# A change to a kernel

A Trainium2 kernel in raw Bass. Each change is traced through the code before it is run; then its result is given, and at the end why.

## The inputs

The reference program's inputs, by name, type and shape:

~~~text
L0_attn_x: float32 [2, 1024, 128]
L0_attn_qkv_w: float32 [384, 128]
L0_attn_qkv_b: float32 [384]
L0_attn_out_w: float32 [128, 128]
L0_attn_out_b: float32 [128]
L0_ffn_ln1_weight: float32 [128]
L0_ffn_ln1_bias: float32 [128]
L0_ffn_ln2_weight: float32 [128]
L0_ffn_ln2_bias: float32 [128]
L0_ffn_qkv_weight: float32 [256, 128]
L0_ffn_proj_weight: float32 [128, 128]
L0_ffn_router_weight: float32 [128, 8]
L0_ffn_moe_w1: float32 [8, 128, 512]
L0_ffn_moe_w2: float32 [8, 512, 128]
~~~

## The kernel

This version passes the check below. Parts that the changes do not touch are left out, as marked.

~~~python
from contextlib import ExitStack
import concourse.bass as bass
from concourse import mybir
F32 = mybir.dt.float32
BF16 = mybir.dt.bfloat16
U32 = mybir.dt.uint32
ALU = mybir.AluOpType
ACT = mybir.ActivationFunctionType
AX = mybir.AxisListType
P = 128
S = 2
N = 1024
D = 128
H = 16
DH = D // H
NB = N // P
NT = S * NB
HALF = N // 2
QUARTER = N // 4
RING = 3
WIDE_RING = 7
TURN_COLS = 32
GROUP = 4
KEPT = 2 * GROUP
SCALE = float(DH) ** -0.5
PARTS = 3
PRODUCTS = PARTS * PARTS * DH
ROW_ALIBI = PRODUCTS
ROW_MAX = ROW_ALIBI + 3 * NB
K_MAX = ROW_MAX
K_EXP = ROW_MAX + PARTS
SLOTS = 4
SAVED = (48, 16, 16, 48)
FIRST = 3
PIECE_BANK = (6, 0, 1, 5, 1, 2, 7, 0)
V_BANK = (2, 7, 6, 0)
TURN_BANK = (4, 5, 3, 4)
W_BANK, LATE_BANK, LAST_BANK = 3, 1, 2
TC = 4
UNITS_C = H // 2
UNITS = NT // TC * UNITS_C
PAIRS_C = UNITS_C // 2
PAIRS = UNITS // 2
HALVES = 2 * UNITS
SPANS = ((0, 4), (4, 4), (8, 4), (12, 2), (14, 2))
BANDS = len(SPANS)
LAST = BANDS - 1
PER_S = 2
FOURS = 24
SMALL = 3
EXPERTS = 8
TOP = 2
CAP = 640
CT = CAP // P
F = 512
FT = F // P
KV = 8
QKV = 256
EPS = 1e-5
LAST_BANKS = (6, 7, 2, 3, 4)
XW = D + 2
TO = D
WEIGHT = D + 1
SMALL_DMAS = 9
WEIGHT_DMAS = 4
FILLS = EXPERTS + TOP * NT // 8
SCATTERS = 2
LAST_GROUPS = ((0, 2), (2, 4), (4, 8), (8, 12), (12, 14), (14, 16))
(RECIP_A, RECIP_B, TURN, PROJECT, HID, STATS0, ROOT0, X1, L1, T1, QKV_MM, SCORE, EXP2, MIX, ATT_T, PROJECT2, HID2,
 STATS2, ROOT2, X2, T2, LOGITS, LESS_MAX, EXP_LOGITS, ROUTE_A, ROUTE_B, RANK, SLOT, SCATTER0, SCATTER1, SCATTER2,
 SCATTER3) = range(32)
STAGES = SCATTER3 + 1
ENTRIES = (PROJECT, T1, QKV_MM, ATT_T, PROJECT2, T2, LOGITS, RANK)
FIRST_AT = {RECIP_A: 3, RECIP_B: 4, TURN: 5, PROJECT: 6, HID: 6, STATS0: 6, ROOT0: 7, X1: 7, L1: 9, T1: 10, QKV_MM: 11,
            SCORE: 11, EXP2: 11, MIX: 11, ATT_T: 11, PROJECT2: 12, HID2: 12, STATS2: 12, ROOT2: 13, X2: 13, T2: 15,
            LOGITS: 16, LESS_MAX: 16, EXP_LOGITS: 17, ROUTE_A: 17, ROUTE_B: 18, RANK: 19, SLOT: 19, SCATTER0: 20,
            SCATTER1: 21, SCATTER2: 22, SCATTER3: 23}
AT = (
    FIRST_AT,
    FIRST_AT,
    {RECIP_A: 3, RECIP_B: 4, TURN: 5, PROJECT: 6, HID: 6, STATS0: 6, ROOT0: 7, X1: 7, L1: 9, T1: 10, QKV_MM: 11,
     SCORE: 11.5, EXP2: 12.25, MIX: 12.5, ATT_T: 13.5, PROJECT2: 14, HID2: 14, STATS2: 14.25, ROOT2: 14.25, X2: 14.5,
     T2: 15.5},
    {RECIP_A: 3, TURN: 3, PROJECT: 4.5, HID: 4.75, STATS0: 4.75, ROOT0: 4.75, X1: 5.25, L1: 6, T1: 6.75, QKV_MM: 7,
     SCORE: 7.25, EXP2: 7.5, MIX: 7.75},
)
TAIL_FIRST = ((LOGITS, 2), (ATT_T, 3))
TAIL = TAIL_FIRST + ((LESS_MAX, 2), (EXP_LOGITS, 2), (PROJECT2, 3), (ROUTE_A, 2), (HID2, 3), (STATS2, 3), (ROOT2, 3),
                     (ROUTE_B, 2), (X2, 3), (RANK, 2), (T2, 3), (RECIP_A, 4), (TURN, 4), (SLOT, 2), (PROJECT, 4),
                     (LOGITS, 3), (HID, 4), (STATS0, 4), (ROOT0, 4), (LESS_MAX, 3), (EXP_LOGITS, 3), (X1, 4),
                     (SCATTER0, 2), (SCATTER1, 2), (ROUTE_A, 3), (L1, 4), (T1, 4), (QKV_MM, 4), (ROUTE_B, 3),
                     (SCATTER2, 2), (SCORE, 4), (RANK, 3), (SCATTER3, 2), (EXP2, 4), (MIX, 4), (ATT_T, 4), (PROJECT2, 4),
                     (SLOT, 3), (HID2, 4), (STATS2, 4), (SCATTER0, 3), (ROOT2, 4), (X2, 4), (T2, 4), (SCATTER1, 3),
                     (LOGITS, 4), (LESS_MAX, 4), (EXP_LOGITS, 4), (ROUTE_A, 4), (ROUTE_B, 4), (RANK, 4), (SLOT, 4),
                     (SCATTER0, 4), (SCATTER1, 4))
def units_of(c):
    return UNITS_C * SPANS[c][1] // TC
def first_unit(c):
    return sum(units_of(k) for k in range(c))
def entries(stage, c):
    return SPANS[c][1] // 2 if stage == QKV_MM else 1
def hooks(half, places=range(4)):
    for place in places:
        for c in range(LAST):
            at = half + place / 4 - 2 * first_unit(c + 1)
            for stage in range(STAGES):
                if AT[c].get(stage, HALVES) == at:
                    yield stage, c
def ring_places():
    exps, late, n, wide = {}, {}, 0, 0
    for half in range(HALVES):
        if half == HALVES - 4:
            wide = n
        for place in range(4):
            for stage, c in hooks(half, (place,)):
                if stage in ENTRIES:
                    late[stage, c] = n
                    n += entries(stage, c)
            if place < 2:
                first = GROUP * (half % 2) + 2 * place
                for j in range(first, first + 2):
                    for e in range(2):
                        exps[half // 2, j, e] = n
                        n += 1
    for stage, c in TAIL:
        if stage in ENTRIES:
            late[stage, c] = n
            n += entries(stage, c)
    return exps, late, wide
EXP_PLACE, LATE_PLACE, WIDE = ring_places()
def ring_of(n):
    return n % RING if n < WIDE else (n - WIDE + RING) % WIDE_RING
def heads_in(m):
    return 4 if m >= FOURS else 2
def head_of(m, e):
    n = heads_in(m)
    u = m % (H // n)
    return 2 * n * (u // 2) + 2 * e + u % 2
def first_block(m):
    return NB // 2 + NB // 4 * ((m - FOURS) // SLOTS) if m >= FOURS else NB // 2 * (m // UNITS_C % 2)
def blocks_in(m):
    return NB // heads_in(m)
TABLES = 2
def loads_of(m):
    if m < FOURS:
        return 5 - 4 * (m == 0) + (m % UNITS_C < SLOTS)
    return (10, 10, 9, 9, 5, 5, 5, 5)[m - FOURS]
def loads_by(m):
    return sum(loads_of(k) for k in range(m % SLOTS, m + 1, SLOTS))
def body(nc, t):
    with ExitStack() as ctx:
        def sb(name, shape, dt=F32):
            return ctx.enter_context(nc.sbuf_tensor(name, shape, dt))
        def sem(name):
            return ctx.enter_context(nc.semaphore(name))
        ps = ctx.enter_context(nc.psum_tensor("ps", [P, 8, 512], F32))
# ... lines 157 to 162 left out
        before, ones = sb("before", [P, P], BF16), sb("ones", [P, P], BF16)
        expert_rank, expert_base = sb("expert_rank", [P, TC * EXPERTS]), sb("expert_base", [P, TC * EXPERTS])
        to_row = sb("to_row", [P, TOP, NT])
        zeros, blank = sb("zeros", [P, 8 * D]), sb("blank", [P, CT, XW])
# ... lines 167 to 172 left out
        k_late = sb("k_late", [P, H // 2, N], BF16)
        parts = k_late[:, 0:6, :].rearrange("p a n -> p (a n)").rearrange("p (y i n) -> p y i n", y=4, i=PARTS)
        v_all = sb("v_all", [P, S * H, NB, DH])
        q_stacks = sb("q_stacks", [K_EXP, SLOTS, N], BF16)
        k_stacks = sb("k_stacks", [K_EXP, SLOTS, 2, N], BF16)
        slope_eye = sb("slope_eye", [P, H, P], BF16)
        v_unit = sb("v_unit", [P, SLOTS, NB, 4, 32])
        distance = sb("distance", [P, P], BF16)
        row_max, max_rest = sb("row_max", [P, 2, NB]), sb("max_rest", [P, 2, NB])
        max_parts, max_turned = sb("max_parts", [P, 2, TURN_COLS], BF16), sb("max_turned", [P, 2, TURN_COLS], BF16)
        no_bits = sb("no_bits", [P, NB])
        probs = sb("probs", [P, KEPT, N])
        out_t = sb("out_t", [P, 2, QUARTER])
        qkv = sb("qkv", [P, NT, QKV])
        x_t = qkv[:, 0:8, :].rearrange("p a n -> p (a n)")
        proj = qkv[:, 8:12, :].rearrange("p (b a) n -> p b (a n)", b=2)
        rest = qkv[:, 12:16, :].rearrange("p (b a) n -> p b (a n)", b=2)
        got = qkv
        heads = sb("heads", [P, 2, 2, 2, QUARTER])
        proj_rest = heads[:].rearrange("p b q k n -> p (b q) (k n)")
        turned = sb("turned", [P, 2, TC * P])
        moved = sb("moved", [P, 2, TC * P])
        hid = sb("hid", [P, 2, TC, D])
        l1 = sb("l1", [P, 2, TC, D])
        prod_mix = sb("prod_mix", [P, 2, TC, 2, D])
        prod, mix = prod_mix[:, 0], prod_mix[:, 1]
        row_of = [sb(f"row_of{k}", [P, NT, XW]) for k in range(TOP)]
        stats = sb("stats", [P, TC, 6])
        mv = [sb(f"mv{i}", [P, NT, 2]) for i in range(3)]
        last_stats = sb("last_stats", [P, NT, 6])
        var_eps = [sb(f"var_eps{i}", [P, NT]) for i in range(4)]
        rstd = [sb(f"rstd{i}", [P, NT]) for i in range(4)]
        shift, normed_var = sb("shift", [P, NT]), sb("normed_var", [P, NT])
        sc, sc_e, sc_p = sb("sc", [P, TC, 2, H]), sb("sc_e", [P, TC, 2, H]), sb("sc_p", [P, TC, 2, H])
        sc_max, sc_sum = sb("sc_max", [P, TC, H]), sb("sc_sum", [P, TC, H])
        logit_in, logit = sb("logit_in", [P, TC, EXPERTS]), sb("logit", [P, TC, EXPERTS])
        lexp, lprob, rest2, cand = (sb(n, [P, TC, EXPERTS]) for n in ("lexp", "lprob", "rest2", "cand"))
        lmax, lsum, best, top_sum = (sb(n, [P, TC]) for n in ("lmax", "lsum", "best", "top_sum"))
        top = [sb(f"top{k}", [P, TC]) for k in range(TOP)]
        hots = sb("hots", [P, TOP, TC * EXPERTS])
        hot = [hots[:, k, :].rearrange("p (a e) -> p a e", e=EXPERTS) for k in range(TOP)]
        hot_any = sb("hot_any", [P, NT, EXPERTS], BF16)
        rank, slot_of, fits = (sb(n, [P, TC * EXPERTS]) for n in ("rank", "slot_of", "fits"))
        picked, slot_f = sb("picked", [P, TOP, TC * EXPERTS]), sb("slot_f", [P, TOP, TC])
        slot_u = [sb(f"slot_u{c}", [P, TOP, w], U32) for c, (_, w) in enumerate(SPANS)]
        minus_half, eps_column, root_of_eps = sb("minus_half", [P, TC]), sb("eps_column", [P, 1]), sb("root_of_eps", [P, 1])
        flat = probs[:].rearrange("p a n -> p (a n)")
        act_t = [flat[:, u * FT * CAP:(u + 1) * FT * CAP].rearrange("p (f n) -> p f n", f=FT) for u in range(2)]
        first_x = 2 * FT * CAP
        x_in = [flat[:, first_x + u * CT * XW:first_x + (u + 1) * CT * XW].rearrange("p (a w) -> p a w", a=CT)
                for u in range(2)]
        first_x_t = first_x + 2 * CT * XW
        x_in_t = [flat[:, first_x_t + u * CAP:first_x_t + (u + 1) * CAP] for u in range(2)]
        y_out = [prod_mix[:, u].rearrange("p b t d -> p (b t d)")[:, 0:CAP].rearrange("p (a d) -> p a d", a=CT)
                 for u in range(2)]
# ... lines 228 to 233 left out
        ld_columns, bq_ready, b_added = sem("ld_columns"), sem("bq_ready"), sem("b_added")
# ... lines 235 to 254 left out
        den_inverse, heads_kept, hid_ready, hid2_ready = (
            sem("den_inverse"), sem("heads_kept"), sem("hid_ready"), sem("hid2_ready"))
# ... lines 257 to 261 left out
        sc_ready, sc_exp, att_ready = sem("sc_ready"), sem("sc_exp"), sem("att_ready")
        rows_ready, base_ready = sem("rows_ready"), sem("base_ready")
        logit_less_max, exp_ready, hot_ready, slots_ready = (
            sem("logit_less_max"), sem("exp_ready"), sem("hot_ready"), sem("slots_ready"))
# ... lines 266 to 278 left out
        E_ = EXPERTS
        block = ctx.enter_context(nc.Block())
        def width(c):
            return SPANS[c][1]
        def tiles(c):
            return range(SPANS[c][0], SPANS[c][0] + width(c))
        def chunk(c):
            return slice(SPANS[c][0], SPANS[c][0] + width(c))
        def rows_of(a, c):
            return a[:, chunk(c), :].rearrange("p a d -> p (a d)")
        def inverses_by(c):
            return sum(width(k) // 2 for k in range(c + 1))
        def keys(m, e):
            if m < FOURS:
                return k_stacks[:, m % SLOTS, e, :]
            k = 4 * (m % SLOTS) + e
            return k_late[:, k, :] if k < H // 2 else k_stacks[:, (k - H // 2) // 2, k % 2, :]
        def queries(m, e):
            n = N // heads_in(m)
            return q_stacks[:, m % SLOTS, n * e:n * (e + 1)]
        def max_pair(k):
            first_bank = RING + 2 * (k % 2)
            return ps[:, first_bank:first_bank + 2, :]
        ps_o = ps[:, 7, 0:QUARTER]
        def turn_of(m):
            return m // SLOTS + 1
        def piece(y):
            s, k = y // 4, y % 4
            return s, (0, 1, 1, 0)[k], (0, 0, 1, 1)[k]
        def late_piece(y):
            return proj[:, 1, :] if y == FIRST else proj_rest[:, y - FIRST - 1, :]
        def first_copies(y, e):
            c, half = piece(y)[1:]
            rows = slice(DH * head_of(0, e), DH * head_of(0, e) + DH)
            for i in range(PARTS):
                to = slice(PARTS * DH * i, PARTS * DH * (i + 1))
                if c == 0:
                    yield (q_stacks[to, 0, HALF * e:HALF * (e + 1)],
                           parts[rows, y, i, :].unsqueeze(1).broadcast_to([DH, PARTS, HALF]))
                else:
                    yield k_stacks[to, 0, e, HALF * half:HALF * (half + 1)], parts[rows, y, :, :]
        def fetch_group(eng, g):
            lo, hi = LAST_GROUPS[g]
            eng.dma_start(got[:, lo:hi, :], yt.rearrange("(a p k) d -> p a (k d)", p=P, k=TOP)[:, lo:hi, :]
                          ).then_inc(fetched[g], 16)
        def shared(g):
            return LAST_GROUPS[g][1] - LAST_GROUPS[g][0] < TC and g > 1
        def each_expert(eng, body):
            body(0, 0)
            with eng.Fori(0, (E_ - 4) // 2) as turn:
                for u in (1, 2):
                    body(turn * 2 + u, u % 2)
            for e in range(E_ - 3, E_):
                body(e, e % 2)
        def has(e, ahead):
            return not isinstance(e, int) or e + ahead < E_
        @block.sync
        def _(sp):
# ... lines 337 to 347 left out
            def first_stack(y):
                sp.wait_ge(q3_ready, y + 1)
                for out, src in first_copies(y, 1):
                    sp.dma_start(out, src).then_inc(loaded_direct, 16)
            def stack_of_four(m, rows):
                k = m % SLOTS
                if k < 2:
                    return k_late[rows, 4 * k:4 * (k + 1), :]
                return k_stacks[rows, 2 * (k - 2):2 * (k - 1), :, :].rearrange("r k e n -> r (k e) n")
# ... lines 357 to 389 left out
            def load_max(m):
                b = m % 2
                sp.wait_ge(max_swapped, m + 1)
                sp.dma_start(max_dram[b], max_turned[:, b, :]).then_inc(max_saved[b], 16)
                sp.wait_ge(max_saved[b], 16 * (m // 2) + 16)
                sp.dma_start(q_stacks[ROW_MAX:K_EXP, m % SLOTS, :].rearrange("a (i b r) -> a i b r", i=NB, b=4),
                             max_dram[b].rearrange("(b a i) r -> a i b r", b=4, a=4)[0:PARTS]
                             ).then_inc(max_loaded[m % SLOTS], 16)
            def send_out(p):
                sp.wait_ge(o_kept, p + 1)
                sp.dma_start(out_dram[p].rearrange("r a n -> a r n"), out_t[:, p % 2, :]).then_inc(out_sent[p % 2], 16)
# ... lines 401 to 442 left out
            def load_w(e, u):
                one = bass.ds(e, 1)
                sp.dma_start(w1[u][:], t["w1"][one].rearrange("o h f -> (o h) f")).then_inc(w_loaded[u], 16)
                sp.dma_start(w2[u][:], t["w2"][one].rearrange("o (a p) h -> p (o a) h", p=P)).then_inc(w_loaded[u], 16)
            def load_x(e, u):
                sp.dma_start(x_in[u], xd.rearrange("(e a p) w -> e p a w", a=CT, p=P)[bass.ds(e, 1)]
                             .rearrange("o p a w -> (o p) a w")).then_inc(x_loaded[u], 16)
# ... lines 450 to 452 left out
            def body(e, u):
                if has(e, 2):
                    sp.wait_ge(e_kept, e + 1)
                    load_x(e + 2, u)
                    sp.wait_ge(y_full, e + 1)
                    load_w(e + 2, u)
# ... lines 459 to 471 left out
        def _(pool):
# ... lines 473 to 493 left out
            for y in range(3):
                pool.wait_ge(q3_ready, y + 1)
                for out, src in first_copies(y, 0):
                    pool.dma_start(out, src).then_inc(first_loaded, 16)
            def split_rest(y):
                s, c, half = piece(y)
# ... lines 500 to 519 left out
            def copy_v(m):
                slot, r, first, n = m % SLOTS, m % 2, m // (2 * UNITS_C) * H + head_of(m, 0), heads_in(m)
                pool.tensor_copy(v_unit[:, slot, :, 0:n, DH * r:DH * (r + 1)],
                                 v_all[:, first:first + 2 * n - 1:2, :, :].rearrange("p e j d -> p j e d")
                                 ).then_inc(v_copied, 1)
            def split_max(m):
                b = m % 2
                src, rst, out = row_max[:, b, :], max_rest[:, b, :], max_parts[:, b, :]
                pool.wait_ge(mx_used, NB * m + NB)
                if m >= 2:
                    pool.wait_ge(max_swapped, m - 1)
                pool.tensor_tensor(out[:, 0:NB], src, no_bits[:], ALU.add).then_inc(split, 1)
                pool.wait_ge(split, 3 * m + 1)
                pool.tensor_tensor(rst, src, out[:, 0:NB], ALU.subtract).then_inc(split, 1)
                pool.wait_ge(split, 3 * m + 2)
                pool.tensor_tensor(out[:, NB:2 * NB], rst, no_bits[:], ALU.add).then_inc(split, 1)
                pool.wait_ge(split, 3 * m + 3)
                pool.tensor_tensor(out[:, 2 * NB:3 * NB], rst, out[:, NB:2 * NB], ALU.subtract).then_inc(max_split, 1)
            def fetch(m):
# ... lines 539 to 585 left out
                if m == UNITS_C:
                    pool.wait_ge(small_loaded, 16 * SMALL_DMAS)
                    for k in range(TOP):
                        pool.tensor_copy(row_of[k][:, :, TO], to_row[:, k, :]).then_inc(rows_ready, 1)
            def inverse_root(i, src, c):
                pool.wait_ge(var_ready[src], c + 1)
                if c == 0:
                    pool.wait_ge(half_set, 2)
                pool.tensor_scalar(var_eps[i][:, chunk(c)], mv[src][:, chunk(c), 1], EPS, None,
                                   ALU.add).then_inc(var_raised[i], 1)
                pool.wait_ge(var_raised[i], c + 1)
                pool.tensor_tensor(rstd[i][:, chunk(c)], var_eps[i][:, chunk(c)], minus_half[:, 0:width(c)],
                                   ALU.pow).then_inc(rstd_ready[i], 1)
            def root_of_normed(c):
                mine = (slice(None), chunk(c))
                for k in range(2):
                    pool.wait_ge(rstd_ready[0] if k == 0 else unit_var, c + 1)
                    pool.tensor_tensor(normed_var[mine], mv[0][:, chunk(c), 1] if k == 0 else normed_var[mine],
                                       rstd[0][mine], ALU.mult).then_inc(unit_var if k == 0 else normed_var_ready, 1)
                pool.wait_ge(normed_var_ready, c + 1)
                pool.tensor_scalar(var_eps[1][mine], normed_var[mine], EPS, None, ALU.add).then_inc(var_raised[1], 1)
                pool.wait_ge(var_raised[1], c + 1)
                pool.tensor_tensor(rstd[1][mine], var_eps[1][mine], minus_half[:, 0:width(c)], ALU.pow).then_inc(rstd_ready[1], 1)
            def late(stage, c):
# ... lines 610 to 614 left out
                if stage == HID and c < SMALL:
                    pool.wait_ge(ring_read, LATE_PLACE[PROJECT, c] + 1)
                    pool.tensor_tensor(hid[:, b].rearrange("p a d -> p (a d)"),
                                       rows_of(x_tok, c), moved[:, b, :],
# ... lines 619 to 628 left out
                if stage == HID2 and c < PER_S:
                    pool.wait_ge(ring_read, LATE_PLACE[PROJECT2, c] + 1)
                    pool.wait_ge(x1_ready, c + 1)
                    pool.tensor_tensor(hid[:, b].rearrange("p a d -> p (a d)"),
# ... lines 633 to 636 left out
                if stage == X2:
# ... lines 638 to 646 left out
                    pool.tensor_tensor(rows_of(x_tok, c),
                                       rows_of(x_tok, c),
                                       hid[:, b, 0:width(c)].rearrange("p a d -> p (a d)"), ALU.add).then_inc(base_ready, 1)
                if SCATTER0 <= stage <= SCATTER3:
                    if stage == SCATTER0:
# ... lines 652 to 685 left out
            def body(e, u):
                for a in range(CT):
                    if e == E_ - 1:
                        pool.wait_ge(tile_kept, a + 1)
                    elif a == 0:
                        pool.wait_ge(y_kept, e + 1)
                    pool.indirect_dma_start(
                        out=yt, out_offset=bass.IndirectOffsetOnAxis(ap=y_to[u][:, a:a + 1], axis=0),
                        in_=y_out[u][:, a, :], in_offset=None, bounds_check=TOP * NT * P - 1,
                        oob_is_err=False).then_inc(y_sent[u], 16)
# ... lines 696 to 698 left out
        def _(pe):
            def turn_tokens(g):
                pe.wait_ge(ld_x[g], 16)
                for j in range(4):
                    mm = pe.transpose(ps[:, TURN_BANK[g], j * P:(j + 1) * P], x_tok[:, 4 * g + j, :], ident[:])
                mm.then_inc(x_turned, 1)
            def project(y):
                s, c, half = piece(y)
                g = s * 2 + half
                pe.matmul(ps[:, PIECE_BANK[y], :], w_t[:, c, :], x_t[:, g * 512:(g + 1) * 512],
                          start=True, stop=True).then_inc(qk_ready, 1)
            def project_v(g):
                for j in range(4):
                    tile = 4 * g + j
                    mm = pe.matmul(ps[:, V_BANK[g], j * P:(j + 1) * P], x_t[:, tile * P:(tile + 1) * P], w_t[:, 2, :],
                                   start=True, stop=True)
                mm.then_inc(v_ready, 1)
# ... lines 716 to 755 left out
            def scores(out, lhs, rhs, m, e, at):
                mm = pe.matmul(out, lhs, rhs, start=True, stop=at is None)
                if at is not None:
                    mm = pe.matmul(out[:, at:at + P], slope_eye[:, head_of(m, e), :], distance[:], start=False, stop=True)
                return mm
            def max_half(m, i, h):
                k, e = NB * m + i, i // blocks_in(m)
                blk = first_block(m) + i % blocks_in(m)
                if h == 0 and k >= 2:
                    pe.wait_ge(mx_used, k - 1)
                mm = scores(max_pair(k)[:, h, :], q_stacks[0:K_MAX, m % SLOTS, P * i:P * (i + 1)],
                            keys(m, e)[0:K_MAX, HALF * h:HALF * (h + 1)], m, e, P * (blk % 4) if blk // 4 == h else None)
                if h == 1:
                    mm.then_inc(mx_full, 1)
            def ring_bank(n):
                if RING <= n < WIDE:
                    pe.wait_ge(ring_read, n - RING + 1)
                elif n == WIDE:
                    pe.wait_ge(mx_used, NB * UNITS)
                elif n >= WIDE + WIDE_RING - RING:
                    pe.wait_ge(ring_read, max(WIDE, n - WIDE_RING + 1))
                return ps[:, ring_of(n), :]
            def exp_half(m, j, e):
                n, per = N // heads_in(m), heads_in(m) // 2
                out, at = ring_bank(EXP_PLACE[m, j, e]), P * (j - first_block(m))
                for i in range(per):
                    mm = scores(out[:, n * i:n * (i + 1)], keys(m, per * e + i)[0:K_EXP, P * j:P * (j + 1)],
                                queries(m, per * e + i)[0:K_EXP], m, per * e + i, at if 0 <= at < n else None)
                mm.then_inc(ring_full, 1)
# ... lines 785 to 800 left out
            def late(stage, c):
# ... lines 802 to 815 left out
                if stage == QKV_MM:
                    pe.wait_ge(ring_read, LATE_PLACE[T1, c] + 1)
                    for j in range(w):
                        if j % 2 == 0:
# ... lines 820 to 832 left out
                if stage == PROJECT2:
                    pe.wait_ge(ring_read, LATE_PLACE[ATT_T, c] + 1)
                    out = ring_bank(n)
                    for j in range(w):
                        mm = pe.matmul(out[:, j * P:(j + 1) * P], turned[:, b, j * P:(j + 1) * P], wp_t[:],
                                       start=True, stop=True)
                if stage == T2:
                    pe.wait_ge(x2_ready, c + 1)
                    out = ring_bank(n)
                    for j, a in enumerate(tiles(c)):
                        mm = pe.transpose(out[:, j * P:(j + 1) * P], row_of[0][:, a, 0:D], ident[:])
                if stage == LOGITS:
                    if c == 0:
                        pe.wait_ge(small_loaded, 16 * SMALL_DMAS)
                    pe.wait_ge(ring_read, LATE_PLACE[T2, c] + 1)
                    out = ring_bank(n)
                    for j in range(w):
                        mm = pe.matmul(out[:, j * EXPERTS:(j + 1) * EXPERTS], turned[:, b, j * P:(j + 1) * P],
                                       router[:], start=True, stop=True)
                if stage == RANK:
                    pe.wait_ge(hot_ready, c + 1)
                    out = ring_bank(n)[:, 0:w * EXPERTS]
# ... lines 855 to 904 left out
            values(UNITS - 1, 1, HALVES)
            for stage, c in TAIL[len(TAIL_FIRST):]:
                late(stage, c)
            def turn_x(e, u):
                pe.wait_ge(x_loaded[u], (e // 2 + 1) * 16 if isinstance(e, int) else (e - u) * 8 + 16)
                if not (isinstance(e, int) and e < 1):
                    pe.wait_ge(e_kept, e)
                for a in range(CT):
                    mm = pe.transpose(ps[:, a // 4, (a % 4) * P:(a % 4 + 1) * P], x_in[u][:, a, 0:D], ident[:])
                mm.then_inc(e_turned, 1)
            def up(e, u):
                pe.wait_ge(e_kept, e + 1)
                if not (isinstance(e, int) and e < 2):
                    pe.wait_ge(w_loaded[u], e // 2 * 32 if isinstance(e, int) else (e - u) * 16)
                for f in range(FT):
                    if not (isinstance(e, int) and e == 0 and f < 2):
                        pe.wait_ge(h_kept, e * FT + (f - 1))
                    for h in range(2):
                        mm = pe.matmul(ps[:, 2 + 2 * (f % 2) + h, 0:CAP // 2], w1[u][:, f * P:(f + 1) * P],
                                       x_in_t[u][:, h * CAP // 2:(h + 1) * CAP // 2], start=True, stop=True)
                    mm.then_inc(h_full, 1)
            def down(e, u):
                if not (isinstance(e, int) and e < 1):
                    pe.wait_ge(y_kept, e)
                for f in range(FT):
                    pe.wait_ge(h_kept, e * FT + (f + 1))
                    for a in range(CT):
                        mm = pe.matmul(ps[:, 6 + a // 4, (a % 4) * P:(a % 4 + 1) * P],
                                       act_t[u][:, f, a * P:(a + 1) * P], w2[u][:, f, :],
                                       start=(f == 0 and a % 4 == 0), stop=(f == FT - 1 and a in (3, CT - 1)))
                mm.then_inc(y_full, 1)
# ... lines 936 to 939 left out
            def down_last(e, u):
                pe.wait_ge(h_kept, e * FT + FT)
                pe.wait_ge(y_kept, e)
                for a in range(CT):
                    for f in range(FT):
                        mm = pe.matmul(ps[:, LAST_BANKS[a], 0:P], act_t[u][:, f, a * P:(a + 1) * P], w2[u][:, f, :],
                                       start=(f == 0), stop=(f == FT - 1))
                    mm.then_inc(tile_full, 1)
            def body(e, u):
                if has(e, 1):
                    turn_x(e + 1, 1 - u)
                if isinstance(e, int) and e == E_ - 1:
                    down_last(e, u)
                    return
                down(e, u)
                if has(e, 1):
                    up(e + 1, 1 - u)
            each_expert(pe, body)
        @block.scalar
        def _(act):
# ... lines 960 to 976 left out
            def save(y):
                s, c, half = piece(y)
                cols = slice(half * 512, (half + 1) * 512)
                if c == 0:
                    for b, ready in enumerate((q1_ready, q2_ready, q3_ready)):
                        act.wait_ge(ready, y + 1)
                        act.dma_start(q_dram[s, :, b, :, cols], parts[:, y % 4, b, :]).then_inc(parts_saved[y % 4], 16)
                else:
                    act.wait_ge(q3_ready, y + 1)
                    act.dma_start(k_dram[s, :, :, :, cols].rearrange("h d p n -> (h d) p n"),
                                 parts[:, y % 4, :, :]).then_inc(parts_saved[y % 4], 16)
            def second_part(y):
                act.wait_ge(r1_ready, y + 1)
                act.copy(parts[:, y % 4, 1, :], rest[:, y % 2, :]).then_inc(q2_ready, 1)
# ... lines 991 to 1018 left out
            def exponent(m, j, e):
                n, k = EXP_PLACE[m, j, e], NB * m + j
                act.wait_ge(ring_full, n + 1)
                if e == 0 and k >= KEPT:
                    act.wait_ge(pv_done, k - KEPT + 1)
                act.activation(probs[:, k % KEPT, HALF * e:HALF * (e + 1)], ps[:, ring_of(n), :],
                               ACT.Exp).then_inc(ring_read, 1)
            def keep_out(p):
                act.wait_ge(pv_done, NB * (2 * p + 2))
                if p >= 2:
                    act.wait_ge(out_sent[p % 2], 16 * (p // 2))
                act.copy(out_t[:, p % 2, :], ps_o).then_inc(o_kept, 1)
            def late(stage, c):
                b, w = c % 2, width(c)
                if stage == L1:
                    act.wait_ge(x1_ready, c + 1)
                    act.wait_ge(rstd_ready[1], c + 1)
                    for j, a in enumerate(tiles(c)):
                        last = act.activation(l1[:, b, j, :], x_tok[:, a, :], ACT.Identity, scale=rstd[1][:, a:a + 1])
                    last.then_inc(l1_ready, 1)
                if stage == EXP2 and c >= PER_S:
                    act.wait_ge(sc_ready, c - PER_S + 1)
                    act.activation(sc_e[:, 0:w], sc[:, 0:w], ACT.Exp, scale=SCALE).then_inc(sc_exp, 1)
                if stage == EXP_LOGITS:
                    act.wait_ge(logit_less_max, c + 1)
                    act.activation(lexp[:, 0:w], logit[:, 0:w], ACT.Exp).then_inc(exp_ready, 1)
# ... lines 1045 to 1048 left out
                bank = ps[:, ring_of(n), 0:w * P]
                if stage in (PROJECT, PROJECT2):
                    act.copy(moved[:, b, 0:w * P], bank).then_inc(ring_read, 1)
                if stage == T1:
                    if c == 0:
                        act.wait_ge(small_loaded, 16 * SMALL_DMAS)
                    act.activation(turned[:, b, 0:w * P], bank, ACT.Identity, bias=ln[:, 1:2],
                                   scale=ln[:, 0:1]).then_inc(ring_read, 1)
                if stage == QKV_MM:
                    for h in range(w // 2):
                        act.wait_ge(ring_full, n + h + 1)
                        first = tiles(c)[2 * h]
                        act.copy(qkv[:, first:first + 2, :].rearrange("p b n -> p (b n)"),
                                 ps[:, ring_of(n + h), :]).then_inc(ring_read, 1)
                if stage == ATT_T:
                    act.copy(turned[:, b, 0:w * P], bank).then_inc(ring_read, 1)
                if stage == T2:
                    act.activation(turned[:, b, 0:w * P], bank, ACT.Identity, bias=ln[:, 3:4],
                                   scale=ln[:, 2:3]).then_inc(ring_read, 1)
                if stage == LOGITS:
                    act.copy(logit_in[:, 0:w].rearrange("p a e -> p (a e)"), bank[:, 0:w * EXPERTS]).then_inc(ring_read, 1)
                if stage == RANK:
                    act.copy(rank[:, 0:w * EXPERTS], bank[:, 0:w * EXPERTS]).then_inc(ring_read, 1)
            for m in range(UNITS):
# ... lines 1073 to 1084 left out
            keep_out(PAIRS - 1)
            for stage, c in TAIL:
                late(stage, c)
            def body(e, u):
                for f in range(FT):
                    act.wait_ge(h_full, e * FT + (f + 1))
                    if not (isinstance(e, int) and e < 2) and f == 0:
                        act.wait_ge(y_full, e - 1)
                    act.activation(act_t[u][:, f, :].rearrange("p (h n) -> p h n", h=2),
                                   ps[:, 2 + 2 * (f % 2):4 + 2 * (f % 2), 0:CAP // 2],
                                   ACT.Gelu).then_inc(h_kept, 1)
# ... lines 1096 to 1105 left out
            for g in range(len(LAST_GROUPS) + 1):
                if g < len(LAST_GROUPS):
                    lo, hi = LAST_GROUPS[g]
                    act.wait_ge(last_var, g + 1)
                    act.activation(var_eps[3][:, lo:hi], mv[2][:, lo:hi, 1], ACT.Sqrt,
                                   bias=eps_column[:, 0:1]).then_inc(last_root, 1)
                if g > 0:
# ... lines 1113 to 1119 left out
        def _(dve):
# ... lines 1121 to 1125 left out
            def keep_turned(g):
                dve.wait_ge(x_turned, g + 1)
                dve.tensor_copy(x_t[:, g * 512:(g + 1) * 512], ps[:, TURN_BANK[g], :]).then_inc(x_kept[g], 1)
# ... lines 1129 to 1131 left out
            def third_part(y):
                dve.wait_ge(q2_ready, y + 1)
                dve.wait_ge(r1_ready, y + 1)
                dve.tensor_tensor(parts[:, y % 4, 2, :], rest[:, y % 2, :], parts[:, y % 4, 1, :],
                                  ALU.subtract).then_inc(q3_ready, 1)
            def second_left(y):
                dve.wait_ge(q1_ready, y + 1)
                if y >= 2:
                    dve.wait_ge(q3_ready, y - 1)
                dve.tensor_tensor(rest[:, y % 2, :], proj[:, y % 2, :], parts[:, y % 4, 0, :],
                                  ALU.subtract).then_inc(r1_ready, 1)
            def keep_v(g):
                s, blk = g // 2, 4 * (g % 2)
                dve.wait_ge(v_ready, g + 1)
                for a in range(4):
                    last = dve.tensor_tensor(
                        v_all[:, s * H:(s + 1) * H, blk + a, :],
                        ps[:, V_BANK[g], a * P:(a + 1) * P].rearrange("p (h d) -> p h d", h=H),
                        bias_all[:, :, 2, :], ALU.add)
                last.then_inc(v_kept, 1)
            for y in range(FIRST):
                second_left(y)
                if y >= 1:
                    third_part(y - 1)
            third_part(FIRST - 1)
            dve.wait_ge(ld_bias, 16)
            for g in range(4):
                keep_v(g)
            def reduce_row(m, i):
                k = NB * m + i
                dve.wait_ge(mx_full, k + 1)
                dve.tensor_reduce(row_max[:, m % 2, i:i + 1], max_pair(k).rearrange("p a n -> p (a n)"),
                                  AX.X, ALU.max).then_inc(mx_used, 1)
            def swap_max(m):
                b = m % 2
                dve.wait_ge(max_split, m + 1)
                if m >= 2:
                    dve.wait_ge(max_saved[b], 16 * (m // 2))
                dve.transpose(max_turned[:, b, :], max_parts[:, b, :]).then_inc(max_swapped, 1)
            n = [0]
            def done(ins):
                n[0] += 1
                ins.then_inc(chain, 1)
                dve.wait_ge(chain, n[0])
            def norm_stats(i, src, c):
                for j in range(width(c)):
                    last = dve.bn_stats(stats[:, j, :], src[:, j, :])
                done(last)
                for j, a in enumerate(tiles(c)):
                    last = dve.bn_aggr(mv[i][:, a, :], stats[:, j, :])
                last.then_inc(var_ready[i], 1)
            def head_cols(c, pos, lo):
                first = tiles(c)[0] - NB * (1 - pos)
                return qkv[:, first:first + width(c), :].rearrange("p b (g c) -> p b g c", g=KV)[:, :, :, lo:lo + DH]
            def query_head(a, pos, r):
                return a[:, :, pos, :].rearrange("p b (g r d) -> p b r g d", g=KV, r=2)[:, :, r]
            def top_one(k, left, w):
                bc = lambda a: a[:, 0:w].unsqueeze(2).broadcast_to([P, w, EXPERTS])
                order = expert_rank[:].rearrange("p (a e) -> p a e", e=EXPERTS)[:, 0:w]
                done(dve.tensor_reduce(top[k][:, 0:w], left[:, 0:w], AX.X, ALU.max))
                done(dve.tensor_tensor(cand[:, 0:w], left[:, 0:w], bc(top[k]), ALU.is_equal))
                done(dve.tensor_tensor(cand[:, 0:w], cand[:, 0:w], order, ALU.mult))
                done(dve.tensor_reduce(best[:, 0:w], cand[:, 0:w], AX.X, ALU.max))
                done(dve.tensor_tensor(hot[k][:, 0:w], order, bc(best), ALU.is_equal))
            def late(stage, c):
                b, w = c % 2, width(c)
                x_rows = rows_of(x_tok, c)
                hid_rows = hid[:, b, 0:w].rearrange("p a d -> p (a d)")
                if stage in (RECIP_A, RECIP_B):
                    q = stage - RECIP_A
                    if q == 0:
                        dve.wait_ge(heads_loaded, 16 * (c + 1 + (c == LAST)))
                    den = heads[:, b, q, 1, :]
                    dve.reciprocal(den, den).then_inc(den_inverse, 1)
                if stage == TURN and c >= SMALL:
                    dve.wait_ge(den_inverse, inverses_by(c))
                    dve.tensor_tensor(turned[:, b, 0:QUARTER], heads[:, b, 0, 0, :], heads[:, b, 0, 1, :],
                                      ALU.mult).then_inc(heads_kept, 1)
                if stage == HID and c >= SMALL:
                    dve.wait_ge(ring_read, LATE_PLACE[PROJECT, c] + 1)
                    dve.wait_ge(b_added, 1)
                    dve.tensor_tensor(hid_rows, x_rows, moved[:, b, 0:w * P], ALU.add).then_inc(hid_ready, 1)
                if stage == STATS0:
                    dve.wait_ge(hid_ready, c + 1)
                    norm_stats(0, hid[:, b], c)
                if stage == X1 and c >= SMALL:
                    dve.wait_ge(rstd_ready[0], c + 1)
                    for j, a in enumerate(tiles(c)):
                        last = dve.tensor_scalar(x_tok[:, a, :], hid[:, b, j, :], mv[0][:, a, 0:1], rstd[0][:, a:a + 1],
                                                 ALU.subtract, ALU.mult)
                    last.then_inc(x1_ready, 1)
                if stage == SCORE and c >= PER_S:
                    dve.wait_ge(ring_read, LATE_PLACE[QKV_MM, c] + entries(QKV_MM, c))
                    for pos in range(2):
                        for r in range(2):
                            last = dve.tensor_tensor(query_head(prod[:, 0:w], pos, r), head_cols(c, 1, DH * r),
                                                     head_cols(c, pos, 16), ALU.mult)
                    done(last)
                    done(dve.tensor_reduce(sc[:, 0:w].rearrange("p b t h -> p (b t h)"),
                                           prod[:, 0:w].rearrange("p b t (h d) -> p (b t h) d", h=H), AX.X, ALU.add))
                    done(dve.tensor_tensor(sc_max[:, 0:w], sc[:, 0:w, 0, :], sc[:, 0:w, 1, :], ALU.max))
                    dve.tensor_tensor(sc[:, 0:w], sc[:, 0:w], sc_max[:, 0:w].unsqueeze(2).broadcast_to([P, w, 2, H]),
                                      ALU.subtract).then_inc(sc_ready, 1)
                if stage == MIX and c >= PER_S:
                    dve.wait_ge(sc_exp, c - PER_S + 1)
                    done(dve.tensor_tensor(sc_sum[:, 0:w], sc_e[:, 0:w, 0, :], sc_e[:, 0:w, 1, :], ALU.add))
                    done(dve.reciprocal(sc_sum[:, 0:w], sc_sum[:, 0:w]))
                    done(dve.tensor_tensor(sc_p[:, 0:w], sc_e[:, 0:w],
                                           sc_sum[:, 0:w].unsqueeze(2).broadcast_to([P, w, 2, H]), ALU.mult))
# ... lines 1241 to 1246 left out
                    dve.tensor_tensor(l1[:, b, 0:w], mix[:, 0:w, 0, :], mix[:, 0:w, 1, :], ALU.add).then_inc(att_ready, 1)
                if stage == HID2 and c >= PER_S:
                    dve.wait_ge(ring_read, LATE_PLACE[PROJECT2, c] + 1)
                    dve.wait_ge(x1_ready, c + 1)
                    dve.tensor_tensor(hid_rows, x_rows, moved[:, b, 0:w * P], ALU.add).then_inc(hid2_ready, 1)
                if stage == STATS2:
                    dve.wait_ge(hid2_ready, c + 1)
                    norm_stats(1, hid[:, b], c)
                if stage == X2 and c >= PER_S:
                    dve.wait_ge(rstd_ready[2], c + 1)
                    for j, a in enumerate(tiles(c)):
                        last = dve.tensor_scalar(row_of[0][:, a, 0:D], hid[:, b, j, :], mv[1][:, a, 0:1],
                                                 rstd[2][:, a:a + 1], ALU.subtract, ALU.mult)
                    last.then_inc(x2_ready, 1)
                if stage == LESS_MAX:
                    dve.wait_ge(ring_read, LATE_PLACE[LOGITS, c] + 1)
                    done(dve.tensor_reduce(lmax[:, 0:w], logit_in[:, 0:w], AX.X, ALU.max))
                    dve.tensor_tensor(logit[:, 0:w], logit_in[:, 0:w], lmax[:, 0:w].unsqueeze(2).broadcast_to(
                        [P, w, EXPERTS]), ALU.subtract).then_inc(logit_less_max, 1)
                if stage == ROUTE_A:
                    if c == 0:
                        dve.wait_ge(small_loaded, 16 * SMALL_DMAS)
# ... lines 1269 to 1274 left out
                    done(dve.scalar_tensor_tensor(out=rest2[:, 0:w], in0=hot[0][:, 0:w], scalar=-2.0, in1=lprob[:, 0:w],
                                                  op0=ALU.mult, op1=ALU.add))
                if stage == ROUTE_B:
                    top_one(1, rest2, w)
                    dve.tensor_tensor(hot_any[:, chunk(c), :], hot[0][:, 0:w], hot[1][:, 0:w], ALU.add).then_inc(hot_ready, 1)
                    done(dve.tensor_tensor(top_sum[:, 0:w], top[0][:, 0:w], top[1][:, 0:w], ALU.add))
                    done(dve.reciprocal(top_sum[:, 0:w], top_sum[:, 0:w]))
                    for k in range(TOP):
                        dve.tensor_tensor(row_of[k][:, chunk(c), WEIGHT], top[k][:, 0:w], top_sum[:, 0:w], ALU.mult)
                if stage == SLOT:
                    we = w * EXPERTS
                    dve.wait_ge(ring_read, LATE_PLACE[RANK, c] + 1)
                    done(dve.tensor_tensor(slot_of[:, 0:we], rank[:, 0:we], expert_base[:, 0:we], ALU.add))
                    done(dve.scalar_tensor_tensor(out=fits[:, 0:we], in0=rank[:, 0:we], scalar=float(CAP),
# ... lines 1289 to 1296 left out
            for m in range(-2, UNITS):
                for i in range(NB):
# ... lines 1299 to 1302 left out
                    if i % GROUP == GROUP - 1 and m >= 0:
                        for stage, c in hooks(2 * m + i // GROUP):
                            late(stage, c)
            for stage, c in TAIL:
                late(stage, c)
            def keep_x(e, u):
                dve.wait_ge(e_turned, e + 1)
                if not (isinstance(e, int) and e < 2):
                    dve.wait_ge(h_full, e * FT - FT)
                    dve.wait_ge(y_kept, e - 1)
                dve.tensor_copy(columns[u][:], x_in[u][:, :, TO:XW])
                dve.tensor_scalar(x_in_t[u], ps[:, 0:2, :].rearrange("p a n -> p (a n)")[:, 0:CAP],
                                  ln[:, 2:3], ln[:, 3:4], ALU.mult, ALU.add).then_inc(e_kept, 1)
            def keep_y(e, u):
                dve.wait_ge(y_full, e + 1)
                if not (isinstance(e, int) and e < 2):
                    dve.wait_ge(y_sent[u], (e - u) * (16 * CT // 2))
                dve.wait_ge(e_kept, e + 1)
                dve.tensor_copy(y_to[u][:], columns[u][:, :, 0])
                for a in range(CT):
                    last = dve.tensor_scalar(y_out[u][:, a, :], ps[:, 6 + a // 4, (a % 4) * P:(a % 4 + 1) * P],
                                             columns[u][:, a, 1:2], None, ALU.mult)
                last.then_inc(y_kept, 1)
# ... lines 1326 to 1340 left out
            for a in range(CT):
                dve.wait_ge(tile_full, a + 1)
                dve.tensor_scalar(y_out[u][:, a, :], ps[:, LAST_BANKS[a], 0:P], columns[u][:, a, 1:2], None,
                                  ALU.mult).then_inc(tile_kept, 1)
            dve.wait_ge(base_ready, BANDS)
            for g in range(len(LAST_GROUPS) + 1):
                if g < len(LAST_GROUPS):
# ... lines 1348 to 1353 left out
                    for a in range(lo, hi):
                        last = dve.bn_stats(last_stats[:, a, :], x_tok[:, a, :])
                    done(last)
                    for a in range(lo, hi):
                        last = dve.bn_aggr(mv[2][:, a, :], last_stats[:, a, :])
                    last.then_inc(last_var, 1)
                if g > 0:
                    lo, hi = LAST_GROUPS[g - 1]
                    dve.wait_ge(last_root, g)
                    done(dve.reciprocal(rstd[3][:, lo:hi], var_eps[3][:, lo:hi]))
                    dve.scalar_tensor_tensor(out=shift[:, lo:hi], in0=mv[2][:, lo:hi, 0], scalar=-1.0,
                                             in1=rstd[3][:, lo:hi], op0=ALU.mult, op1=ALU.mult).then_inc(last_scale, 1)
                    if shared(g - 1):
                        dve.wait_ge(last_var, g)
                        a = hi - 1
                        dve.tensor_scalar(x_tok[:, a, :], x_tok[:, a, :], mv[2][:, a, 0:1], rstd[3][:, a:a + 1],
                                          ALU.subtract, ALU.mult).then_inc(normed_rest, 1)
def constants():
    import numpy as np
    def bf16_bits(a):
        return (np.asarray(a, np.float32).view(np.uint32) >> 16).astype(np.uint16)
# ... lines 1375 to 1386 left out
    return {
# ... lines 1388 to 1394 left out
        "c_experts": np.stack([np.tile(EXPERTS - experts_, TC),
                               np.tile(CAP * experts_ - EXPERTS * CAP, TC)]).astype(np.float32),
# ... lines 1397 to 1399 left out
def program(nc, t):
    t["q_dram"] = nc.dram_tensor("q_dram", [S, H, PARTS, DH, N], BF16).ap()
    t["k_dram"] = nc.dram_tensor("k_dram", [S, H, DH, PARTS, N], BF16).ap()
    t["out_dram"] = nc.dram_tensor("out_dram", [PAIRS, 2 * DH, 8, QUARTER], F32).ap()
    t["max_dram"] = nc.dram_tensor("max_dram", [2, P, TURN_COLS], BF16).ap()
    t["xd"] = nc.dram_tensor("xd", [EXPERTS * CAP, XW], F32).ap()
    t["yt"] = nc.dram_tensor("yt", [TOP * NT * P, D], F32).ap()
    body(nc, t)
NAMES = {
# ... lines 1409 to 1413 left out
def kernel(**inputs):
# ... lines 1415 to 1420 left out
    for short, value in {**named, **constants()}.items():
        a = _np.ascontiguousarray(value)
        arrays[f"in_{short}"] = a
        ap = nc.dram_tensor(f"in_{short}", a.shape, mybir.dt.from_np(a.dtype), kind="ExternalInput").ap()
        t[short] = ap.bitcast(BF16) if a.dtype == _np.uint16 else ap
    t["out"] = nc.dram_tensor("out_0", [S, N, D], F32, kind="ExternalOutput").ap()
# ... lines 1427 to 1429 left out
~~~

## The check

Each version is built for the chip and then run in the instruction-level simulator with its race detector on. The run must end, and the outputs must be finite and agree with the reference within bounds. A version can fail by a data race, a semaphore race, a deadlock, NaN or inf, wrong values, a read of memory that it has not written, or a refusal by the build. The simulator fills memory that was never written with NaN and refuses most reads of bytes that still belong to an earlier tile.

## Change 1, to the kernel above

~~~diff
--- before.py
+++ after.py
@@ -81,18 +81,17 @@
     {RECIP_A: 3, RECIP_B: 4, TURN: 5, PROJECT: 6, HID: 6, STATS0: 6, ROOT0: 7, X1: 7, L1: 9, T1: 10, QKV_MM: 11,
      SCORE: 11.5, EXP2: 12.25, MIX: 12.5, ATT_T: 13.5, PROJECT2: 14, HID2: 14, STATS2: 14.25, ROOT2: 14.25, X2: 14.5,
      T2: 15.5},
-    {RECIP_A: 3, TURN: 3, PROJECT: 4.5, HID: 4.75, STATS0: 4.75, ROOT0: 4.75, X1: 5.25, L1: 6, T1: 6.75, QKV_MM: 7,
-     SCORE: 7.25, EXP2: 7.5, MIX: 7.75},
+    {RECIP_A: 3, TURN: 3, PROJECT: 4.5, HID: 4.75, STATS0: 4.75, ROOT0: 4.75, X1: 5.25, L1: 6},
 )
-TAIL_FIRST = ((LOGITS, 2), (ATT_T, 3))
-TAIL = TAIL_FIRST + ((LESS_MAX, 2), (EXP_LOGITS, 2), (PROJECT2, 3), (ROUTE_A, 2), (HID2, 3), (STATS2, 3), (ROOT2, 3),
-                     (ROUTE_B, 2), (X2, 3), (RANK, 2), (T2, 3), (RECIP_A, 4), (TURN, 4), (SLOT, 2), (PROJECT, 4),
-                     (LOGITS, 3), (HID, 4), (STATS0, 4), (ROOT0, 4), (LESS_MAX, 3), (EXP_LOGITS, 3), (X1, 4),
-                     (SCATTER0, 2), (SCATTER1, 2), (ROUTE_A, 3), (L1, 4), (T1, 4), (QKV_MM, 4), (ROUTE_B, 3),
-                     (SCATTER2, 2), (SCORE, 4), (RANK, 3), (SCATTER3, 2), (EXP2, 4), (MIX, 4), (ATT_T, 4), (PROJECT2, 4),
-                     (SLOT, 3), (HID2, 4), (STATS2, 4), (SCATTER0, 3), (ROOT2, 4), (X2, 4), (T2, 4), (SCATTER1, 3),
-                     (LOGITS, 4), (LESS_MAX, 4), (EXP_LOGITS, 4), (ROUTE_A, 4), (ROUTE_B, 4), (RANK, 4), (SLOT, 4),
-                     (SCATTER0, 4), (SCATTER1, 4))
+TAIL_FIRST = ((LOGITS, 2), (T1, 3))
+TAIL = TAIL_FIRST + ((LESS_MAX, 2), (EXP_LOGITS, 2), (QKV_MM, 3), (ROUTE_A, 2), (SCORE, 3), (EXP2, 3), (ROUTE_B, 2),
+                     (MIX, 3), (RANK, 2), (ATT_T, 3), (RECIP_A, 4), (TURN, 4), (PROJECT2, 3), (PROJECT, 4), (SLOT, 2),
+                     (HID2, 3), (HID, 4), (STATS0, 4), (ROOT0, 4), (STATS2, 3), (X1, 4), (ROOT2, 3), (L1, 4), (X2, 3),
+                     (T1, 4), (T2, 3), (QKV_MM, 4), (LOGITS, 3), (LESS_MAX, 3), (EXP_LOGITS, 3), (SCATTER0, 2),
+                     (SCATTER1, 2), (ROUTE_A, 3), (SCORE, 4), (EXP2, 4), (SCATTER2, 2), (MIX, 4), (ROUTE_B, 3), (ATT_T, 4),
+                     (PROJECT2, 4), (RANK, 3), (HID2, 4), (STATS2, 4), (SCATTER3, 2), (ROOT2, 4), (SLOT, 3), (X2, 4),
+                     (SCATTER0, 3), (T2, 4), (SCATTER1, 3), (LOGITS, 4), (LESS_MAX, 4), (EXP_LOGITS, 4), (ROUTE_A, 4),
+                     (ROUTE_B, 4), (RANK, 4), (SLOT, 4), (SCATTER0, 4), (SCATTER1, 4))
 def units_of(c):
     return UNITS_C * SPANS[c][1] // TC
 def first_unit(c):
@@ -197,7 +196,7 @@
         prod_mix = sb("prod_mix", [P, 2, TC, 2, D])
         prod, mix = prod_mix[:, 0], prod_mix[:, 1]
         row_of = [sb(f"row_of{k}", [P, NT, XW]) for k in range(TOP)]
-        stats = sb("stats", [P, TC, 6])
+        stats = sb("stats", [P, 2, TC, 6])
         mv = [sb(f"mv{i}", [P, NT, 2]) for i in range(3)]
         last_stats = sb("last_stats", [P, NT, 6])
         var_eps = [sb(f"var_eps{i}", [P, NT]) for i in range(4)]
@@ -1175,10 +1174,10 @@
                 dve.wait_ge(chain, n[0])
             def norm_stats(i, src, c):
                 for j in range(width(c)):
-                    last = dve.bn_stats(stats[:, j, :], src[:, j, :])
+                    last = dve.bn_stats(stats[:, i, j, :], src[:, j, :])
                 done(last)
                 for j, a in enumerate(tiles(c)):
-                    last = dve.bn_aggr(mv[i][:, a, :], stats[:, j, :])
+                    last = dve.bn_aggr(mv[i][:, a, :], stats[:, i, j, :])
                 last.then_inc(var_ready[i], 1)
             def head_cols(c, pos, lo):
                 first = tiles(c)[0] - NB * (1 - pos)
@@ -1210,6 +1209,7 @@
                 if stage == HID and c >= SMALL:
                     dve.wait_ge(ring_read, LATE_PLACE[PROJECT, c] + 1)
                     dve.wait_ge(b_added, 1)
+                    dve.wait_ge(base_ready, c - 1)
                     dve.tensor_tensor(hid_rows, x_rows, moved[:, b, 0:w * P], ALU.add).then_inc(hid_ready, 1)
                 if stage == STATS0:
                     dve.wait_ge(hid_ready, c + 1)
~~~

### Trace

1. The hunks, in order.
 - `AT[3]` loses T1, QKV_MM, SCORE, EXP2 and MIX. Ring numbers (`LATE_PLACE`), and so the PSUM banks of late entries, change.
 - `TAIL_FIRST` and `TAIL` are reordered. Bands 2, 3 and 4 interleave differently over `turned`, `moved`, `hid`, `l1`, `prod`, `sc*`, `logit*`, `rank`, `hots`.
 - `stats` becomes `[P, 2, TC, 6]`, 96 bytes a partition larger.
 - `norm_stats` indexes `stats[:, i, j, :]`.
 - DVE's HID, for c of 3 or 4, gains `dve.wait_ge(base_ready, c - 1)`.

2. Is every stage still traced once and in dependency order? The spans give `units_of` = 8, 8, 8, 4, 4, so `first_unit(4)` = 28 and band 3's hooks stand at half 56 + at. L1 of band 3 lies at 62. The tail then holds for band 3: T1, QKV_MM, SCORE, EXP2, MIX, ATT_T, PROJECT2, HID2, STATS2, ROOT2, X2, T2, LOGITS, LESS_MAX, EXP_LOGITS, ROUTE_A, ROUTE_B, RANK, SLOT, SCATTER0, SCATTER1. Band 4 runs from RECIP_A to SCATTER1 in order, and band 2 from LOGITS to SCATTER3. None is missing or doubled. The printed tail loops of PE, ACT and DVE walk the one tuple, so a wait on a stage earlier in the tuple cannot form a cycle among them.

3. PE runs `TAIL_FIRST` inside `values(UNITS - 1, 1, HALVES)`, before its last value matmuls. Can T1 of band 3 there block on something that needs that last `values`? T1 needs l1 of band 3. ACT makes it at half 62 after `act.wait_ge(x1_ready, c + 1)` and `act.wait_ge(rstd_ready[1], c + 1)`, from half 61.25 and from the pool. ACT's exponents of unit 31 wait for `pv_done` of k - 7, whose latest value belongs to unit 30. None needs unit 31's second half. The body of `values` is partly left out, but these printed counts do not reach it.

4. Ring. `wide` is n at half 60, and `ring_of` goes to `(n - WIDE + RING) % WIDE_RING`: n = WIDE, +1, +2, +3 give banks 3, 4, 5, 6, covered by `pe.wait_ge(mx_used, NB * UNITS)`. n = WIDE+4 gives bank 0 and waits `ring_read` for max(WIDE, WIDE-2) = WIDE. Later n wait for n-6, the previous user of that bank. The two removed hook entries (T1 at 62.75, QKV_MM at 63) lie after half 60 and get tail numbers instead. QKV_MM of band 3 is one entry (`SPANS[3][1] // 2` = 1), matched by one ACT copy. ACT reads the tail in the same tuple order, so `ring_read` counts stay in step. Bank 7 stays with `ps_o`.

5. `turned[:, 0]`: TURN of band 4 on DVE overwrites what PE's LOGITS of band 2 reads. Does DVE know that matmul is done? LESS_MAX of band 2 stands earlier on DVE and waits `ring_read, LATE_PLACE[LOGITS, c] + 1`; ACT increments that only after `ring_full`. Covered. `turned[:, 1]`: T1 of band 3 overwrites PROJECT's input after PROJECT's ring entry was read; ATT_T overwrites after QKV_MM's entry; T2 after PROJECT2's. ACT passes each of those entries first.

6. `moved[:, 0]`: ACT's PROJECT of band 4 overwrites what DVE's HID2 of band 2 read at half 62. The matmul's `turned` input comes from DVE's TURN of band 4, which sits behind HID2 and the `done` waits of ROUTE_A, ROUTE_B and MIX. `moved[:, 1]`: PROJECT2 of band 3 needs MIX of band 3, which is behind HID of band 3 on DVE.

7. `hid[:, 0]`: now HID of band 4 runs before X2 of band 3. Who still reads `hid[:, 0]` of band 2? The pool's X2 adds `hid[:, b, 0:width(c)]` into `x_tok` and increments `base_ready`. The new wait for c=4 is `base_ready >= 3`, reached after bands 0, 1 and 2. For c=3 it is 2, covering band 1, which used `hid[:, 1]`. Could the wait hang? X2 of band 2 hooks at 48 + 14.5 = 62.5, before the tail; X2 of band 1 at 32 + 13 = 45, before HID of band 3 at 60.75. Lines 638 to 646 of the pool's X2 are left out, but the printed increment is one per band, matching the later `dve.wait_ge(base_ready, BANDS)`. The wait is reachable and orders the overwrite.

8. `hid[:, 1]`: HID2 of band 3 precedes HID of band 4 on DVE, in different halves. HID2 overwrites what X1 of band 3 read on DVE; SCORE's and MIX's `done` waits lie between. HID2 of band 4 overwrites `hid[:, 0]` after X1 of band 4, again with waits between.

9. `stats`: the DVE order is now STATS0 of band 4 then STATS2 of band 3. `last.then_inc(var_ready[i], 1)` has no wait on DVE, so a shared buffer would let `bn_stats` overwrite rows that `bn_aggr` reads; the Trainium skill's VectorE page says the drain does not by itself make same-engine dependences safe. With index i, rows are separate: i is 0 or 1 only, and the third norm uses `last_stats`. For the same i, STATS2 of 3 and of 4 are separated by X2 of band 3, which waits `rstd_ready[2]` and so `var_ready[1]`. STATS0 of 3 and 4 are separated by X1's wait on `rstd_ready[0]`.

10. `sc`, `sc_e`, `prod`: SCORE 3, EXP2 3, MIX 3 all precede SCORE 4. MIX 3 waits `sc_exp` 2, so ACT has finished reading `sc` before SCORE 4 writes it; EXP2 4 waits `sc_ready` 3, after MIX 3. `l1[:, 1]`: MIX 3 overwrites it after SCORE's wait on QKV_MM's read, which follows T1. `l1[:, 0]`: ACT writes L1 of band 4 after its own ATT_T of band 2, whose `ring_full` covers PE's read.

11. Routing scratch. ACT writes `logit_in` of band 3 after EXP_LOGITS 2, which waits `logit_less_max` 3. EXP_LOGITS 3 writes `lexp` after `logit_less_max` 4, behind ROUTE_A 2. `hots`: SLOT 2 precedes ROUTE_A 3, and SLOT 3 precedes ROUTE_A 4. `rank` of band 3 needs `hot_ready` 4 from ROUTE_B 3, which is behind SLOT 2 on DVE. Each closes on a printed wait.

12. Semaphore counts are by band (`c + 1`), and for each stage bands still come in rising order: ATT_T 3 before 4, SLOT 2, 3, 4, and so on. ROOT0 4 ahead of ROOT2 3 on the pool uses `var_ready[0]` against `var_ready[1]`, separate semaphores. `var_eps` and `rstd` are chunked per band.

13. Weighing. No certain fault appeared. The riskiest access is HID of band 4 writing `hid[:, 0]`, closed by `dve.wait_ge(base_ready, c - 1)`; next is STATS2 of band 3 right after STATS0 of band 4, closed by `stats[:, i, j, :]`. What remains open is the left-out pool code in `late`, where a data race would be the likeliest kind. The forecast is a pass.

Verdict before the run: it passes the check (chance of passing: 85 in 100).

### Result

The version passed the check. It also gave the right result on a Trainium2 chip.

## Why change 1 passed

A near version failed with a data race:

~~~text
RaceCondition: Single-core race (core 0)
WRITE(hid) without proper synchronization with prior op READ(hid) which is Pool instruction #332, but this WRITE is only synchronized with Pool instructions through #330.
Prior Instruction I-1178 :  PL TensorTensor wait:S[hid2_ready]>=3 out=[dt.float32@x_tok_set+1024:[[2048, 128], [1, 512]]] in=[dt.float32@x_tok_set+1024:[[2048, 128], [1, 512]], dt.float32@hid_set:[[1024, 128], [1, 512]]] op=AluOpType.add  update:S[base_ready]++1
[cut]
~~~

From that version to this one:

~~~diff
--- before.py
+++ after.py
@@ -197,5 +197,5 @@
         prod, mix = prod_mix[:, 0], prod_mix[:, 1]
         row_of = [sb(f"row_of{k}", [P, NT, XW]) for k in range(TOP)]
-        stats = sb("stats", [P, TC, 6])
+        stats = sb("stats", [P, 2, TC, 6])
         mv = [sb(f"mv{i}", [P, NT, 2]) for i in range(3)]
         last_stats = sb("last_stats", [P, NT, 6])
@@ -1175,8 +1175,8 @@
             def norm_stats(i, src, c):
                 for j in range(width(c)):
-                    last = dve.bn_stats(stats[:, j, :], src[:, j, :])
+                    last = dve.bn_stats(stats[:, i, j, :], src[:, j, :])
                 done(last)
                 for j, a in enumerate(tiles(c)):
-                    last = dve.bn_aggr(mv[i][:, a, :], stats[:, j, :])
+                    last = dve.bn_aggr(mv[i][:, a, :], stats[:, i, j, :])
                 last.then_inc(var_ready[i], 1)
             def head_cols(c, pos, lo):
@@ -1210,4 +1210,5 @@
                     dve.wait_ge(ring_read, LATE_PLACE[PROJECT, c] + 1)
                     dve.wait_ge(b_added, 1)
+                    dve.wait_ge(base_ready, c - 1)
                     dve.tensor_tensor(hid_rows, x_rows, moved[:, b, 0:w * P], ALU.add).then_inc(hid_ready, 1)
                 if stage == STATS0:
~~~

The place most easily broken is `hid[:, 0]`. The new `TAIL` puts `(HID, 4)` before `(X2, 3)`, so DVE's HID of band 4 can write `hid[:, 0]` while Pool's X2 of band 2 still reads it. In the old order DVE first ran `(X2, 3)`, whose `dve.wait_ge(rstd_ready[2], c + 1)` needs Pool's ROOT2 of band 3, traced after Pool's X2 of band 2. That wait now comes too late.

The added `dve.wait_ge(base_ready, c - 1)` replaces it: for c = 4 it asks for 3, and Pool's X2 adds one per band, so bands 0, 1 and 2 have been added. For c = 3 it asks for 2, which covers band 1 and `hid[:, 1]`.

The near version lacks that line. Its message names I-1178, a Pool add with `x_tok_set+1024` (8 × 128, so band 2's first tile), `hid_set` at offset 0, `hid2_ready>=3` and `base_ready`: Pool's X2 of band 2. The writer is cut off; it is likely HID of band 4. By the message, this write lacked synchronization that reaches the earlier read: it reached only Pool #330, not #332. The `stats` lines differ too, but the message does not concern them; their effect alone is not run.

The trace in hindsight. The forecast was right. Step 7 decided it: it asked who still reads `hid[:, 0]` of band 2, named Pool's X2, and closed it with `base_ready >= 3`; the near run confirms that hazard.

Step 4 is false in one place: "Later n wait for n-6". For n = WIDE + 5 the code gives max(WIDE, WIDE - 1) = WIDE; n - 6 holds from WIDE + 6 on. The bank stays covered.

Steps 3 and 7 leaned on left-out parts, `values` and lines 638 to 646. The pass settles both for the checker: `values` did not block, and the wait was met. The need for step 9's split `stats` is not run, and the VectorE page that step cites speaks of a same-engine read-after-write, while the overwrite of `stats` would be a write after a read.

To carry over. When a tail order is rearranged so that a later band's write to a double-buffered tile moves ahead of another stage, check whether that stage's wait was what ordered the write after another engine's last read of the same half, and which wait now does so.
